# A change to a kernel

A Trainium2 kernel in raw Bass. Each change is traced through the code before it is run; then its result is given, and at the end why.

## The inputs

From the reference program:

~~~python
kernel_name = 'mk_conv_preact_d2_conv_nchw192_cf5e6d'
~~~

The reference program's inputs, by name, type and shape:

~~~text
x: float32 [16, 192, 56, 56]
L0_conv_Wk: float32 [192, 192]
L0_conv_Wv: float32 [192, 192]
L0_conv_Wr: float32 [192, 192]
L0_conv_Wo: float32 [192, 192]
L0_conv_ln_g: float32 [192]
L0_conv_ln_b: float32 [192]
L0_conv_w_decay: float32 [192]
L0_conv_u: float32 [192]
L1_conv_g1: float32 [192]
L1_conv_b1: float32 [192]
L1_conv_g2: float32 [192]
L1_conv_b2: float32 [192]
L1_conv_W_in_x: float32 [384, 192]
L1_conv_W_in_z: float32 [384, 192]
L1_conv_conv_w_f: float32 [384, 4]
L1_conv_conv_b_f: float32 [384]
L1_conv_W_xproj_f: float32 [44, 384]
L1_conv_W_dt_f: float32 [384, 12]
L1_conv_dt_bias_f: float32 [384]
L1_conv_A_log_f: float32 [384, 16]
L1_conv_D_f: float32 [384]
L1_conv_conv_w_b: float32 [384, 4]
L1_conv_conv_b_b: float32 [384]
L1_conv_W_xproj_b: float32 [44, 384]
L1_conv_W_dt_b: float32 [384, 12]
L1_conv_dt_bias_b: float32 [384]
L1_conv_A_log_b: float32 [384, 16]
L1_conv_D_b: float32 [384]
L1_conv_W_out: float32 [192, 384]
L1_conv_b_out: float32 [192]
~~~

## The kernel

This version passes the check below. Parts that the changes do not touch are left out, as marked.

~~~python
from contextlib import ExitStack
import concourse.bass as bass
from concourse import mybir
F32 = mybir.dt.float32
ALU = mybir.AluOpType
ACT = mybir.ActivationFunctionType
B, C, L = 16, 192, 3136
CP, CJ = 96, 2
T, NC = 448, 7
EJ = 3
NS = 16
R = 12
# ... lines 13 to 18 left out
T1 = T + 1
# ... lines 20 to 27 left out
DECAY, DUBANK, YBANK, WBANK = (0, 2), 4, 5, (6, 7)
class Waits:
    def __init__(self, e):
        self.e, self.at = e, {}
    def wait_ge(self, sem, value):
        if value > self.at.get(sem.num, 0):
            self.e.wait_ge(sem, value)
            self.at[sem.num] = value
# ... lines 36 to 39 left out
def side_schedule():
    pe, act, dve, pool, sp = [], [], [], [], []
    def conv(i, e, t):
        if (i, e) == (0, 0):
            dve.append((t, "cd", i, e))
        else:
            pe.append((t, "cv", i, e))
        act.extend([(t + 1.9, "c1", i, e), (t + 2.6, "c2", i, e), (t + 3.2, "c3", i, e), (t + 3.9, "c4", i, e)])
        dve.append((t + 4.6, "xc", i, e))
    def step_size(i, e, t):
        pe.append((t, "t", i, e))
        act.extend([(t + 1, "t1", i, e), (t + 2, "t2", i, e), (t + 2.6, "t3", i, e)])
        dve.append((t + 2.9, "td", i, e))
# ... lines 53 to 56 left out
    def project(i, t, u, v):
        pe.append((t, "xp", i, 0))
        act.append((t + v, "p1", i, 0))
# ... lines 60 to 68 left out
    def gate(i, e, t):
        pe.append((t, "z", i, e))
        act.extend([(t + 2, "z1", i, e), (t + 2.7, "z2", i, e), (t + 3.3, "z3", i, e), (t + 4, "z4", i, e)])
        pool.append((t + 4.8, "g", i, e))
    for i in range(NI):
        s = CHUNK[i][0]
# ... lines 75 to 87 stand in the diff
                act.append((t + u + 1.2, "xe", i, e))
                conv(i, e, t + v)
            project(i, t + 15.6, (1.2, 1.7, 4.7), 1.2)
        else:
            sp += [(t - 8, "xl", i, 0), (t + 9, "nl", i, 0)]
# ... lines 93 to 99 left out
            for k in range(CJ):
                o = t + 2 * PER + (6.4, 7.9)[k]
                pe.append((o, "o", i, k))
                dve.append((o + 1.5, "ou", i, k))
# ... lines 104 to 114 left out
    sp.append((PER * NC, "pl", NI - 1, 0))
    dve += [(PER * (i + 2) + 12 if i < NI - 2 else Q - 9, "st", CHUNK[i][1], 0) for i in range(NC, NI - 1)]
    dve += [(PER * 9 + 20, "st", 0, 0), (Q - 8.5, "ga", 0, 0), (Q - 6.5, "gb", 0, 0), (Q - 2.5, "gd", 0, 0)]
    pe += [(Q - 7.5, "gm", 0, 0), (Q - 4.5, "gv", 0, 0), (Q - 1.5, "gw", 0, 0), (Q + 0.2, "oa", NI - 1, 0),
           (Q + 0.3, "oa", NI - 1, 1), (Q + 9, "gk", 0, 0)]
# ... lines 120 to 126 stand in the diff
        banks = WBANK if t >= -10 else [*WBANK, 0, 1, 2, 3]
        b = banks[k % len(banks)] if t < -10 else min(banks, key=lambda n: until.get(n, -99))
        until[b] = release[name, i, e]
        jobs[name, i, e] = (k, b, used.get(b, 0))
        used[b] = used.get(b, 0) + 1
        if t < -10:
            first = dict(used)
    jobs["cv", 0, 0] = (None, DUBANK, 0)
# ... lines 135 to 145 left out
def build(nc, d, ctx):
    def sb(name, shape, dt=F32):
        return ctx.enter_context(nc.sbuf_tensor(name, shape, dt))
    def sem(name):
        return ctx.enter_context(nc.semaphore(name))
# ... lines 151 to 156 stand in the diff
    wuv = sb("wuv", [128, 2, 4])
    outb = sb("outb", [CP, CJ])
    bout = sb("bout", [CP, CJ])
    half = sb("half", [128, 1])
    wx = sb("wx", [CP, CJ, 384])
    wz = sb("wz", [CP, CJ, 384])
    vec1 = sb("vec1", [CP, 4, CJ])
    wout = sb("wout", [128, EJ, C])
    bxz = sb("bxz", [128, 3, EJ])
    xpw = [sb(f"xpw{s}", [128, EJ, 64]) for s in range(2)]
    wdt = [sb(f"wdt{s}", [R + 1, 384]) for s in range(2)]
    Am = [sb(f"A{s}", [128, 2 * EJ, NP]) for s in range(2)]
    rep = sb("rep", [128, 128])
    diag = sb("diag", [128, EJ, 4, 128])
    skipd = sb("skipd", [128, 2, EJ, 128])
    zero = sb("zero", [128, EJ, 3])
    vece = [sb(f"vece{s}", [128, 4, EJ]) for s in range(2)]
    tap = sb("tap", [128, 2, EJ * 4])
    mv = sb("mv", [CP, CJ, 2])
    gs = sb("gs", [CP, 6, CJ])
    st = sb("st", [CP, CJ, NC, 6])
    eps = sb("eps", [128, 1])
    x1 = sb("x1", [CP, CJ, L])
# ... lines 180 to 186 stand in the diff
    s_last = sem("last_x_stored")
    cd = nc.dram_tensor("bc_rows", (2, 2 * NS, T), F32, kind="Internal").ap()
    nd = nc.dram_tensor("x_normed", (NC, CP, CJ, T), F32, kind="Internal").ap()
    xd = nc.dram_tensor("x_projected", (NC + 1, 128, EJ, T), F32, kind="Internal").ap()
    dd = nc.dram_tensor("taps", (2, 128, EJ, 4, 128), F32, kind="Internal").ap()
# ... lines 192 to 194 left out
    loads = [
        (ident, d["c_ident"]), (grp, d["c_grp"]), (rep, d["c_rep"]), (ones, d["c_ones"]),
        (w0[:, :, 0:C], d["wk"]), (w0[:, :, C:2 * C], d["wv"]), (w0[:, :, 2 * C:3 * C], d["wr"]),
        (wo[0], d["wo0"]), (wo[1], d["wo1"]), (lnv, d["lnv"]), (wuv[:, :, 0:2], d["wuv"]), (bout, d["b_out"]),
        (wx, d["wx"]), (wz, d["wz"]), (vec1, d["vec1"]), (wout, d["wout"]),
    ]
    for s in range(2):
# ... lines 202 to 207 stand in the diff
    s_ws, s_wm = sem("first_stats"), sem("first_mean")
    s_wz, s_wg, s_wd = sem("zero_set"), sem("taps_built"), sem("taps_stored")
    all_w = 16 * len(loads)
    class Norm:
        def __init__(self, ph, banks):
            self.v, self.t, self.a = sem(ph + "_stat_vec"), sem(ph + "_stat_sum"), sem(ph + "_stat_exp")
            self.pm, self.pv = (ps[0:CP, b, 0:CJ] for b in banks)
        def vector(self, e, w, base):
            w.wait_ge(self.t, 1)
            e.tensor_tensor(gs[:, 0, :], mv[:, :, 0], self.pm, ALU.subtract).then_inc(self.v, 1)
            w.wait_ge(self.v, base + 1)
            e.tensor_tensor(gs[:, 1, :], gs[:, 0, :], gs[:, 0, :], ALU.mult).then_inc(self.v, 1)
# ... lines 220 to 222 left out
            e.tensor_scalar(gs[:, 3, :], self.pv, 1e-5, None, ALU.add, ALU.bypass).then_inc(self.v, 1)
            w.wait_ge(self.a, 2)
            e.scalar_tensor_tensor(gs[:, 5, :], self.pm, -1.0, gs[:, 4, :], ALU.mult, ALU.mult).then_inc(self.v, 1)
# ... lines 226 to 231 left out
        def scalar(self, e, w, base):
            w.wait_ge(self.v, base + 4)
            e.activation(gs[:, 3, :], gs[:, 3, :], ACT.Ln).then_inc(self.a, 1)
            w.wait_ge(self.a, 1)
            e.activation(gs[:, 4, :], gs[:, 3, :], ACT.Exp, scale=-0.5).then_inc(self.a, 1)
    b_v0, b_t0, b_a0, b_ws, b_bm, b_bi, b_k = (sem("b_" + k) for k in (
        "stat_vec", "stat_sum", "stat_exp", "scaled", "bias_sum", "bias", "k"))
# ... lines 239 to 241 left out
    def product(e, b, m, s, t):
        f, r = chunk_of(s), chunk_of(NC - 1 - s)
        o = C * m
        for i in range(CJ):
            last = dict(start=i == 0, stop=i == 1)
            if t == 0:
                k = e.matmul(ps[:, b, 0:T], ws[:, i, o:o + 128], f[:, i, :], **last)
            if t == 1:
                k = e.matmul(ps[:, b, 0:T], ws[:, i, o:o + 128], rev(r[:, i, :], 1), **last)
            if t == 2:
                e.matmul(ps[0:64, b, 0:T], ws[:, i, o + 128:o + C], f[:, i, :], **last)
                k = e.matmul(ps[64:128, b, 0:T], ws[:, i, o + 128:o + C], rev(r[:, i, :], 1), **last)
        return k
    class Before:
# ... lines 256 to 263 left out
        def centre(self, b):
            self.e.tensor_tensor(gs[:, 0, :], mv[:, :, 0], ps[0:CP, b, 0:CJ], ALU.subtract).then_inc(b_v0, 1)
        def square(self):
            self.w.wait_ge(b_v0, 3)
            self.e.activation(gs[:, 1, :], gs[:, 0, :], ACT.Square).then_inc(b_a0, 1)
# ... lines 269 to 272 left out
        def root(self, b):
            e, w = self.e, self.w
            w.wait_ge(b_t0, 1)
            e.activation(gs[:, 3, :], ps[0:CP, b, CJ:2 * CJ], ACT.Ln, bias=eps[0:CP, :]).then_inc(b_a0, 1)
            w.wait_ge(b_a0, 2)
            e.activation(gs[:, 4, :], gs[:, 3, :], ACT.Exp, scale=-0.5).then_inc(b_a0, 1)
        def scaled(self):
            self.w.wait_ge(b_a0, 3)
            for i in range(CJ):
                self.e.activation(ws[:, i, :], w0[:, i, :], ACT.Copy, scale=gs[:, 4, i:i + 1]).then_inc(b_ws, 1)
        def shift(self, b):
            e, w = self.e, self.w
            w.wait_ge(b_a0, 3)
            e.scalar_tensor_tensor(gs[:, 5, :], ps[0:CP, b, 0:CJ], -1.0, gs[:, 4, :], ALU.mult, ALU.mult).then_inc(b_v0, 1)
        def bias(self, b):
# ... lines 288 to 301 left out
        def biases(self, b):
# ... lines 303 to 305 left out
            return e.activation(bi[:, 2:4], ps[:, b, 2 * CJ + 2:2 * CJ + 4], ACT.Identity, bias=CLAMP)
# ... lines 307 to 310 left out
    with nc.Block() as blk:
# ... lines 312 to 325 left out
        def _(e):
            e.preload_act_table_set("natural_log_exp_and_others")
            e.wait_ge(s_w, all_w)
            e.activation(wuv[:, :, 2], wuv[:, :, 0], ACT.Exp).then_inc(s_we, 1)
            for s in range(2):
                e.activation(Am[s][:, :, :], Am[s][:, :, :], ACT.Exp).then_inc(s_we, 1)
            e.wait_ge(s_wv, 3)
            e.activation(wuv[:, :, 3], wuv[:, :, 3], ACT.Exp).then_inc(s_we, 1)
# ... lines 334 to 339 left out
        def _(e):
            e.wait_ge(s_w, all_w)
            e.wait_ge(s_we, 1)
            e.tensor_scalar(wuv[:, :, 2], wuv[:, :, 2], -1.0, None, ALU.mult, ALU.bypass).then_inc(s_wv, 1)
# ... lines 344 to 346 left out
            e.tensor_scalar(wuv[:, :, 3], wuv[:, :, 3], 40.0, None, ALU.min, ALU.bypass).then_inc(s_wv, 1)
            e.wait_ge(s_we, 4)
            e.tensor_scalar(wuv[:, :, 3], wuv[:, :, 3], -1.0, None, ALU.add, ALU.bypass)
            e.wait_ge(s_wb, 8)
            e.tensor_copy(outb[:, :], ps[0:CP, 0, 0:CJ])
            e.tensor_copy(bxz[:, 0, :], ps[:, 1, 0:EJ])
            e.tensor_copy(bxz[:, 1, :], ps[:, 2, 0:EJ])
# ... lines 354 to 361 stand in the diff
                e.tensor_scalar(Am[s][:, :, :], Am[s][:, :, :], -1.0, None, ALU.mult, ALU.bypass)
                e.tensor_scalar(vece[s][:, 3, :], vece[s][:, 0, :], CLAMP, None, ALU.add, ALU.bypass)
                for j in range(EJ):
                    e.tensor_scalar(skipd[:, s, j, :], ident[:, :], vece[s][:, 2, j:j + 1], None, ALU.mult, ALU.bypass)
            e.memset(zero[:, :, :], 0.0).then_inc(s_wz, 1)
            for s in (1, 0):
                if not s:
                    e.wait_ge(s_wd, 32)
                for j in range(EJ):
                    for k in range(4):
                        m = e.tensor_scalar(diag[:, j, k, :], ident[:, :], tap[:, s, 4 * j + k:4 * j + k + 1], None,
                                            ALU.mult, ALU.bypass)
# ... lines 374 to 385 left out
        def _(e):
            e.wait_ge(s_w, all_w)
            for o in range(CJ):
                e.matmul(ps[0:CP, 0, o:o + 1], wo[0][:, o * CP:(o + 1) * CP], lnv[:, 1, 0:1], start=True, stop=False)
                e.matmul(ps[0:CP, 0, o:o + 1], wo[1][0:64, o * CP:(o + 1) * CP], lnv[0:64, 1, 1:2], start=False,
                         stop=True).then_inc(s_wb, 1)
            for i, (wt, b) in enumerate(((wx, 1), (wz, 3))):
                for o in range(EJ):
                    for j in range(CJ):
# ... lines 395 to 400 stand in the diff
            p.bias(3)
            p.first_keys()
    at = [0]
    def take(*shape, parts=128, phase=None):
# ... lines 405 to 411 left out
        assert at[0] <= arena_n, at[0]
# ... lines 413 to 428 left out
    Ot = take(6, T1 + 3, phase=1)[:, :, 0:T1]
    s1 = take(2, T1)
    bq = take(3, 2 * T1)
# ... lines 432 to 438 left out
    b_ag, b_in = (sem("b_" + k) for k in ("aggr", "init"))
    b_v, b_kv, b_o, b_ed, b_s2, b_s1, b_eb, b_ea = (sem("b_" + k) for k in
                                                         ("v", "kcopy", "max", "edge", "db", "da", "eb", "ea"))
    b_bv, b_sc, b_dn, b_ca, b_ln, b_iv, b_tn, b_nw, b_y = (sem("b_" + k) for k in
                                                           ("bv", "scan", "dennum", "carry", "ln", "inv", "newt",
                                                            "newton", "y"))
    b_r, b_r1, b_r2, b_r3, b_rg = (sem("b_" + k) for k in ("recept", "rrelu", "rexp", "rln", "gate"))
    b_ha, b_h, b_mn, b_hc, b_sq, b_vr, b_rl, b_rs, b_hn, b_op, b_xo = (
        sem("b_" + k) for k in ("hadd", "h", "mean", "cent", "sq", "var", "rln2", "rsq", "hn", "out", "x"))
    b_hx, b_hv = sem("b_hadd_v"), sem("b_h_v")
    b_xb, b_t, b_xa = sem("b_x_biased"), sem("b_out_scaled"), sem("b_x_added")
    s_sw = [sem(f"y_swapped{s}") for s in range(MID + 1)]
# ... lines 451 to 454 left out
    def atile(u):
        b = 2 * (u % 2)
        return ps[:, b:b + 2, :].rearrange("p a b -> p (a b)")[:, 0:2 * T1]
    def seg(ap):
        return ap.rearrange("p (a b) -> p a b", a=2)[:, :, 1:T1]
# ... lines 460 to 491 left out
    def plan0():
# ... lines 493 to 501 left out
        rounds = {
            MID: dict(mA=14.4, mM=15.2, hc=15.6, sq=15.8, vr=16, rs=16.5, hn=17, o0=17.2, o1=17.9, x0=17.8, x1=18.4),
            MID + 1: dict(mA=18.6, mM=18.7, hc=19.4, sq=19.6, vr=19.7, rs=20.2, hn=20.6, o0=20.8, o1=21.5, x0=23.5, x1=23.77),
            MID + 2: dict(mA=21.2, mM=21.3, hc=22.6, sq=22.8, vr=22.5, rs=23.0, o0=23.3, o1=23.8),
            MID + 3: dict(mA=23.5, mM=23.6, hc=23.81, sq=23.9, vr=24.2, rs=24.3, o0=24.3, o1=24.5)}
        for n, (s, c) in enumerate(CLOSE):
# ... lines 508 to 512 left out
            act += [(r["sq"], "sq", n, 0), (r["rs"], "rs", n, 0)]
# ... lines 514 to 522 left out
    def layer0_vector(e):
        w = Waits(e)
        for k in range(3):
            e.memset(Ot[:, 2 * k, 0:1], -1e38).then_inc(b_in, 1)
            e.memset(bq[:, k, 0:T1 + 1:T1], 0.0).then_inc(b_in, 1)
# ... lines 528 to 530 left out
        def side(g):
            for name, n, k in steps.due(g):
                if name == "h":
# ... lines 534 to 539 left out
                    e.tensor_tensor(a, a, sg[:, m, :], ALU.mult).then_inc(b_hv, 1)
# ... lines 541 to 545 left out
                if name == "hc":
                    w.wait_ge(b_mn, n + 1)
                    e.tensor_tensor(ha, ha, o, ALU.subtract).then_inc(b_hc, 1)
                    e.tensor_tensor(hm, hm, rev(o[late_rows, :], f), ALU.subtract).then_inc(b_hc, 1)
                if name == "hn":
                    w.wait_ge(b_rs, n + 1)
                    e.tensor_tensor(ha, ha, o, ALU.mult).then_inc(b_hn, 1)
                    e.tensor_tensor(hm, hm, rev(o[late_rows, :], f), ALU.mult).then_inc(b_hn, 1)
# ... lines 554 to 559 left out
                if name == "t":
                    w.wait_ge(b_op, nth(n, k) + 1)
                    w.wait_ge(b_rs, n + 1)
                    e.tensor_tensor(tt[:, LAST.index((n, k)), :], half_out(n, k), rd[0:CP, n - 3, :], ALU.mult).then_inc(b_t, 1)
# ... lines 564 to 566 left out
        for U in range(ROUNDS):
            if U < NU:
# ... lines 569 to 574 left out
                e.tensor_tensor_scan(Ot[:, 2 * t + s % 2, 1:T1], wuv[:, h, 2:3].to_broadcast([128, T]),
                                     ps[:, KB, 0:T], Ot[:, 2 * t + 1 - s % 2, T:T1] if s else -1e38, ALU.add,
                                     ALU.max).then_inc(b_o, 1)
            u = U - 2
            if 0 <= u < NU:
# ... lines 580 to 582 left out
                e.scalar_tensor_tensor(both(dn[:, u % 3, :]), seg(bq[:, u % 3, :]), wuv[:, u % 3 // 2, 3:4],
                                       seg(atile(u)), ALU.mult, ALU.add).then_inc(b_dn, 1)
            side(U - 0.5)
            u = U - 1
            if 0 <= u < NU:
# ... lines 588 to 590 left out
                e.scalar_tensor_tensor(bq[:, u % 3, T1 + 1:2 * T1], ps[:, VB, 0:T], bi[:, u % 3 // 2:u % 3 // 2 + 1],
                                       bq[:, u % 3, 1:T1], ALU.add, ALU.mult).then_inc(b_bv, 1)
            u = U - 3
            if 0 <= u < NU:
                t = tn[:, u % 2, :]
                w.wait_ge(b_tn, u + 1)
                e.scalar_tensor_tensor(t, t, 2.0, rc[:, u % 2, :], ALU.subtract, ALU.mult).then_inc(b_nw, 1)
            u = U - 1
            if 0 <= u < NU:
# ... lines 600 to 603 left out
                e.tensor_tensor_scan(atile(u), atile(u), bq[:, u % 3, :], 0.0, ALU.mult, ALU.add).then_inc(b_sc, 1)
# ... lines 605 to 611 left out
    def layer0_tensor(e):
# ... lines 613 to 618 left out
        def side(g):
            for name, n, k in steps.due(g):
# ... lines 621 to 642 left out
                if name == "mM":
                    gated(w, s)
                    for m in two:
                        rows, f = late(m)
                        e.matmul(stat(m), ones[rows, :], rev(ys[rows, 3 * s + 2, :], f), start=False,
                                 stop=True).then_inc(b_mn, 1)
                if name == "vr":
                    for m in two:
                        w.wait_ge(b_sq, 2 * m + 1)
                        e.matmul(stat(m), ones[:, :], sq[:, 2 * (m % 2), :], start=True, stop=False)
                    for m in two:
                        rows, f = late(m)
                        w.wait_ge(b_sq, 2 * m + 2)
                        e.matmul(stat(m), ones[rows, :], rev(sq[rows, 2 * (m % 2) + 1, :], f), start=False,
# ... lines 657 to 689 left out
    def layer0_scalar(e):
# ... lines 691 to 696 left out
        def side(g):
            for name, n, k in steps.due(g):
                o = ps[:, JB[n % 2], 0:T] if name in ("r1", "r2") else stat(n)
                if name == "r1":
                    w.wait_ge(b_r, n + 1)
                    e.activation(o, o, ACT.Relu, bias=bi[:, 2 + GATES[n][0] // 2:3 + GATES[n][0] // 2]).then_inc(b_r1, 1)
                    w.wait_ge(b_r1, n + 1)
                    e.activation(o, o, ACT.Exp, scale=-1.0, bias=CLAMP).then_inc(b_r2, 1)
                if name == "r2":
                    w.wait_ge(b_r2, n + 1)
                    e.activation(o, o, ACT.Ln, bias=1.0).then_inc(b_r3, 1)
                    w.wait_ge(b_r3, n + 1)
                    e.activation(sg[:, n, :], o, ACT.Exp, scale=-1.0, bias=half[:, :]).then_inc(b_rg, 1)
                if name in ("sq", "rs"):
                    s, c = CLOSE[n]
                    rows, f = late(n)
                if name == "sq":
                    w.wait_ge(b_hc, 2 * n + 2)
                    w.wait_ge(b_vr, n - 1)
                    e.activation(sq[:, 2 * (n % 2), :], ys[:, 3 * c, :], ACT.Square).then_inc(b_sq, 1)
                    e.activation(sq[rows, 2 * (n % 2) + 1, :], ys[rows, 3 * s + 2, :], ACT.Square).then_inc(b_sq, 1)
                if name == "xb":
# ... lines 719 to 721 left out
                    e.activation(x1[:, k, ch(c)], chunk_of(c)[:, k, :], ACT.Identity, bias=outb[:, k:k + 1]).then_inc(b_xb, 1)
                if name == "rs":
                    w.wait_ge(b_vr, n + 1)
                    e.activation(o, o, ACT.Ln, bias=eps[:, :]).then_inc(b_rl, 1)
                    w.wait_ge(b_rl, n + 1)
                    e.activation(rd[:, n - 3, :] if n > 2 else o, o, ACT.Exp, scale=-0.5).then_inc(b_rs, 1)
        copy(0)
        for U in range(ROUNDS):
            u = U - 2
            if 0 <= u < NU:
                w.wait_ge(b_dn, u + 1)
                w.wait_ge(b_nw, u - 1)
                e.activation(rc[:, u % 2, :], dn[:, u % 3, 0:T], ACT.Ln).then_inc(b_ln, 1)
                w.wait_ge(b_ln, u + 1)
                e.activation(rc[:, u % 2, :], rc[:, u % 2, :], ACT.Exp, scale=-1.0).then_inc(b_iv, 1)
# ... lines 737 to 739 left out
            if U < NU:
                s, t = divmod(U, 3)
                if U + 3 < NU:
                    w.wait_ge(b_o, U + 1)
                    w.wait_ge(b_s1, U - 2)
                    e.activation(Ot[:, 2 * t + 1 - s % 2, 0:1], Ot[:, 2 * t + s % 2, T:T1], ACT.Copy).then_inc(b_ed, 1)
                w.wait_ge(b_s2, U + 1)
                b = bq[:, t, 1:T1]
                e.activation(b, b, ACT.Exp).then_inc(b_eb, 1)
                w.wait_ge(b_s1, U + 1)
                w.wait_ge(b_dn, U - 1)
                e.activation(both(atile(U)), s1[:, U % 2, :].unsqueeze(1).to_broadcast([128, 2, T1]), ACT.Exp,
                             bias=wuv[:, t // 2, 2:3]).then_inc(b_ea, 1)
            u = U - 1
            if 0 <= u < NU - 3:
                w.wait_ge(b_sc, u + 1)
                e.activation(bq[:, u % 3, 0:T1 + 1:T1], atile(u)[:, T:2 * T1:T1], ACT.Copy).then_inc(b_ca, 1)
            side(U)
    def layer0_pool(e):
        w = Waits(e)
        steps = Steps(plan0_pool)
        def side(g):
            for name, s, k in steps.due(g):
# ... lines 763 to 777 left out
                e.tensor_tensor(a, a, sg[:, m, :], ALU.mult).then_inc(b_h, 1)
        for U in range(ROUNDS):
            if U < NU:
# ... lines 781 to 784 left out
                e.tensor_tensor(bq[:, t, 1:T1], kk[:, U % 2, :], Ot[:, 2 * t + s % 2, 1:T1],
                                ALU.subtract).then_inc(b_s2, 1)
# ... lines 787 to 789 left out
                e.tensor_tensor(s1[:, U % 2, 1:T1], Ot[:, 2 * t + s % 2, 0:T], Ot[:, 2 * t + s % 2, 1:T1],
                                ALU.subtract).then_inc(b_s1, 1)
            u = U - 2
            if 0 <= u < NU:
                w.wait_ge(b_iv, u + 1)
                w.wait_ge(b_y, u - 1)
                e.tensor_tensor(tn[:, u % 2, :], dn[:, u % 3, 0:T], rc[:, u % 2, :], ALU.mult).then_inc(b_tn, 1)
            u = U - 3
            if 0 <= u < NU:
                w.wait_ge(b_nw, u + 1)
                e.tensor_tensor(ys[:, u, :], dn[:, u % 3, T:2 * T], tn[:, u % 2, :], ALU.mult).then_inc(b_y, 1)
# ... lines 801 to 808 left out
    nrm = take(2, CJ * T, parts=CP)
    xh = [take(EJ, T + 3) for _ in range(2)]
    xc = take(NXC, T, phase=0)
# ... lines 812 to 818 left out
    bb = take(NB, 2 * T1)
    hh = take(NH, 2 * T1 + 2, phase=0)[:, :, 0:2 * T1]
# ... lines 821 to 826 left out
    tmp = gz[0:CP, :, :]
    plans, jobs, first = side_schedule()
    plan_pe, plan_act, plan_dve, plan_pool, plan_sp = plans
    n1 = Norm("c", (5, 6))
    c_ex, c_rs, c_bv, c_bp, c_sc, c_ca, c_mc, c_sm, c_ya, c_yv = (
        sem("c_" + k) for k in ("decay", "reset", "bprod_v", "bprod_p", "scan", "carry", "mulc", "sum", "yfwd", "ybwd"))
    c_wt, c_cd, c_st = sem("c_job"), sem("c_conv_v"), sem("c_stat")
    c_wf = [sem(f"c_free{b}") for b in range(8)]
    c_ns, c_nc, c_nq, c_nr, c_nm = (sem("c_" + k) for k in ("nsc", "ncen", "nsq", "nrs", "nrm"))
    c_pad, c_xh, c_c1, c_c2, c_c3, c_c4 = (sem("c_" + k) for k in ("pad", "halo", "crel", "cexp", "cln", "csig"))
    c_t1, c_t2, c_t3, c_du, c_dp = (sem("c_" + k) for k in ("tabs", "texp", "tln", "du", "dups"))
    c_z1, c_z2, c_z3, c_z4, c_g = (sem("c_" + k) for k in ("zrel", "zexp", "zln", "zsig", "gate"))
    s_nw, s_xw, s_yw, s_cw, s_dg, s_out = (sem(k) for k in ("n_stored", "xp_stored", "y_stored", "bc_stored",
                                                            "taps_loaded", "x_stored"))
    s_xl, s_nl, s_yl = ([sem(f"{k}{b}") for b in range(2)] for k in ("xp_loaded", "n_loaded", "y_loaded"))
    s_dt, s_du = ([sem(f"{k}{b}") for b in range(n)] for k, n in (("dt_spread", 2 * NR2), ("du_spread", NR2)))
    s_bl, s_cl = ([sem(f"{k}{G}") for G in range(4)] for k in ("b_loaded", "c_loaded"))
    sems1 = [n1.v, n1.t, n1.a, c_ex, c_rs, c_bv, c_bp, c_sc, c_ca, c_mc, c_sm, c_ya, c_yv, c_wt, c_cd, c_st, *c_wf, c_ns, c_nc,
             c_nq, c_nr, c_nm, c_pad, c_xh, c_c1, c_c2, c_c3, c_c4, c_t1, c_t2, c_t3, c_du,
             c_dp, c_z1, c_z2, c_z3, c_z4, c_g, s_nw, s_xw, s_yw, s_cw, s_dg, s_out, *s_xl, *s_nl, *s_yl, *s_dt, *s_du, *s_bl, *s_cl]
    def filled(w, name, i, e=0):
        if (name, i, e) == ("cv", 0, 0):
            w.wait_ge(c_cd, 4)
            return
        w.wait_ge(c_wt, jobs[name, i, e][0] + 1)
    def bank_of(name, i, e=0):
        return jobs[name, i, e][1]
# ... lines 854 to 859 stand in the diff
        return r, i, e, p, CHUNK[i][0]
    def two(ap):
        return ap.rearrange("p (a b) -> p a b", a=2)[:, :, 0:T]
    def decays(q):
        b = DECAY[q % 2]
        return ps[:, b:b + 2, :].rearrange("p a b -> p (a b)")[:, 0:2 * T1]
# ... lines 866 to 877 left out
        w.wait_ge(c_yv, r - EJ * NC)
    def layer1_tensor(e):
        w = Waits(e)
        n1.tensor(e, w, 0)
# ... lines 882 to 888 stand in the diff
            return ps[:, b, 0:T]
        def side(g):
            for name, i, k in steps.due(g):
                s, c = CHUNK[i]
                if name == "dp":
                    r = EJ * i + k
                    freed(w, "cv", 0, 0)
                    w.wait_ge(c_du, r + 1)
                    w.wait_ge(c_bv, NV[NP * r])
                    e.matmul(ps[:, DUBANK, 0:T], rep[64:128, :], du[64:128, r % NDU, :], start=True,
                             stop=True).then_inc(c_dp, 1)
                    continue
                if name == "n1":
# ... lines 902 to 917 stand in the diff
                                     stop=j == 1)
                    m.then_inc(c_wt, 1)
                if name == "cv":
                    if s:
                        w.wait_ge(s_xl[i % 2], 32 * ((i - NC) // 2 + 1))
                        w.wait_ge(s_dg, 16)
                    else:
                        freed(w, "x", i, k)
# ... lines 926 to 928 left out
                    for q in range(4):
                        h = 3 - q if s else q
                        m = e.matmul(o, diag[:, k, q, :], xh[i % 2][:, k, h:h + T], start=q == 0, stop=q == 3)
                    m.then_inc(c_wt, 1)
                if name == "xp":
                    o = job(name, i, k)
                    for j in range(EJ):
                        r = EJ * i + j
                        freed(w, "cv", i, j)
                        m = e.matmul(o[0:64, :], xpw[s][:, j, :], xc[:, r % NXC, :], start=j == 0, stop=j == EJ - 1)
                    m.then_inc(c_wt, 1)
                if name == "t":
                    freed(w, "xp", i)
                    o = job(name, i, k)
                    e.matmul(o, wdt[s][:, k * 128:(k + 1) * 128], res[0:R + 1, :], start=True, stop=True).then_inc(c_wt, 1)
                if name == "z":
                    w.wait_ge(s_nl[i % 2], 16 * ((i - NC) // 2 + 1))
                    o = job(name, i, k)
                    for j in range(CJ):
                        m = e.matmul(o, wz[:, j, k * 128:(k + 1) * 128], nrm[:, i % 2, j * T:j * T + T], start=j == 0,
                                     stop=j == 1)
                    m.then_inc(c_wt, 1)
                if name == "gm":
                    job(name, i, k)
                    before.mean(bank_of("gm", 0)).then_inc(c_wt, 1)
                if name == "gv":
                    before.variance(bank_of("gm", 0))
                if name == "gw":
                    before.bias(bank_of("gm", 0))
# ... lines 958 to 972 left out
                if not i:
                    busy(e, *behind.get((name, k), (0, 0)))
        side(-10)
        for g in range(-2, Q + LAG):
            q = g - LAG
            if 0 <= q < Q:
                r, i, k, p, s = pair(q)
                y = ps[:, YBANK, 0:T]
                if p == 0:
                    y_free(w, r)
                    freed(w, "cv", i, k)
                    e.matmul(y, skipd[:, s, k, :], xc[:, r % NXC, :], start=True, stop=False)
                if s and p == NP - 1:
                    w.wait_ge(s_yl[i % 2], 16 * ((i - NC) // 2 + 1))
                    e.matmul(y, ident[:, :], yf[:, k, :], start=False, stop=False)
                if p % 2:
                    w.wait_ge(c_mc, q + 1)
                    for a in range(2):
                        for h in range(2):
                            m = e.matmul(ps[64 * h:64 * h + 64, YBANK, 0:T], rep[:, 0:64],
                                         pr[:, (q - 1 + h) % NPR, a * T:a * T + T], start=False,
                                         stop=p == NP - 1 and a == 1)
                            if a:
                                m.then_inc(c_sm, 1)
            side(g)
# ... lines 998 to 1009 stand in the diff
            for name, i, k in steps.due(g):
                if name == "st":
                    w.wait_ge(s_ld[i], 16)
                    for j in range(CJ):
# ... lines 1014 to 1019 left out
                if name == "gb":
                    filled(w, "gm", 0)
                    before.centre(bank_of("gm", 0))
                    continue
                if name == "gd":
                    before.shift(bank_of("gm", 0))
# ... lines 1026 to 1047 stand in the diff
                    for q in range(4):
                        h, g = xh[0][:, k, q:q + T], tap[:, 0, 4 * k + q:4 * k + q + 1]
                        w.wait_ge(c_cd, q)
                        if not q:
                            e.tensor_scalar(o, h, g, None, ALU.mult, ALU.bypass).then_inc(c_cd, 1)
                        else:
                            e.scalar_tensor_tensor(o, h, g, o, ALU.mult, ALU.add).then_inc(c_cd, 1)
                if name == "xc":
                    w.wait_ge(c_c4, r + 1)
                    b = bank_of("cv", i, k)
                    o = xc[:, r % NXC, :]
                    e.scalar_tensor_tensor(o, ps[:, b, 0:T], vece[s][:, 0, k:k + 1], o, ALU.add,
                                           ALU.mult).then_inc(c_wf[b], 1)
                if name == "td":
                    w.wait_ge(c_t3, r + 1)
                    b = bank_of("t", i, k)
                    o = dt[:, r % NDT, :]
                    e.scalar_tensor_tensor(o, ps[:, b, 0:T], 0.0, o, ALU.max, ALU.add).then_inc(c_wf[b], 1)
                if name == "ye":
# ... lines 1067 to 1069 left out
                    if i > NC:
                        filled(w, "o", i - 1, CJ - 1)
                    e.tensor_tensor(gy[:, k, :], gz[:, k, :], ps[:, YBANK, 0:T], ALU.mult).then_inc(c_yv, 1)
                if name == "ou":
                    filled(w, "o", i, k)
                    b = bank_of("o", i, k)
                    x = x1[:, k, ch(c)]
                    e.scalar_tensor_tensor(x, ps[0:CP, b, 0:T], bout[:, k:k + 1], x, ALU.add,
                                           ALU.add).then_inc(c_wf[b], 1)
        def product(q):
# ... lines 1080 to 1083 left out
            e.tensor_tensor(two(bb[:, q % NB, :]), ps[:, DUBANK, 0:T].unsqueeze(1).to_broadcast([128, 2, T]),
                            br[:, p - 1:p + 1, :], ALU.mult).then_inc(c_bv, 1)
        def scan(q):
# ... lines 1087 to 1093 left out
            e.tensor_tensor_scan(rev(hh[:, q % NH, 0:W2], s), rev(decays(q)[:, 0:W2], s), rev(bb[:, q % NB, 0:W2], s),
                                 car[:, 2 * k + p % 2, n:n + 1] if i % NC else 0.0, ALU.mult, ALU.add).then_inc(c_sc, 1)
# ... lines 1096 to 1103 left out
    def layer1_scalar(e):
        w = Waits(e)
        n1.scalar(e, w, 0)
        steps = Steps(plan_act)
        before = Before(e, w)
        def side(g):
            for name, i, k in steps.due(g):
# ... lines 1111 to 1115 left out
                if name == "ge":
                    before.root(bank_of("gm", 0))
# ... lines 1118 to 1121 left out
                if name == "gi":
                    before.biases(bank_of("gm", 0)).then_inc(c_wf[bank_of("gm", 0)], 1)
                    continue
                if name == "ns":
                    w.wait_ge(n1.v, 5)
                    if i > 1:
                        filled(w, "x", i - 2, EJ - 1)
                        w.wait_ge(s_nw, 16 * (i - 1))
                    for j in range(CJ if i else 1):
# ... lines 1131 to 1148 stand in the diff
                        filled(w, "cv", i - 2, EJ - 1)
                    e.activation(xh[i % 2][:, :, 0:3], xh[(i - 1) % 2][:, :, T:T + 3], ACT.Copy).then_inc(c_xh, 1)
                if name == "xe":
                    filled(w, "x", i, k)
                    b = bank_of("x", i, k)
                    if i > 1:
                        filled(w, "cv", i - 2, EJ - 1)
                        w.wait_ge(s_xw, 16 * (i - 1))
                    e.activation(xh[i % 2][:, k, 3:T + 3], ps[:, b, 0:T], ACT.Identity,
                                 bias=bxz[:, 0, k:k + 1]).then_inc(c_wf[b], 1)
                if name == "c1":
                    filled(w, "cv", i, k)
# ... lines 1161 to 1163 left out
                    e.activation(xc[:, r % NXC, :], ps[:, bank_of("cv", i, k), 0:T], ACT.Relu,
                                 bias=vece[s][:, 3, k:k + 1]).then_inc(c_c1, 1)
                if name == "c2":
                    o = xc[:, r % NXC, :]
                    w.wait_ge(c_c1, r + 1)
                    e.activation(o, o, ACT.Exp, scale=-1.0, bias=CLAMP).then_inc(c_c2, 1)
                if name == "c3":
                    o = xc[:, r % NXC, :]
                    w.wait_ge(c_c2, r + 1)
                    e.activation(o, o, ACT.Ln, bias=1.0).then_inc(c_c3, 1)
                if name == "c4":
                    o = xc[:, r % NXC, :]
                    w.wait_ge(c_c3, r + 1)
                    e.activation(o, o, ACT.Exp, scale=-1.0).then_inc(c_c4, 1)
                if name == "p1":
                    filled(w, "xp", i)
                    b = bank_of("xp", i)
                    if i:
                        w.wait_ge(s_cw, 16 * i)
                        filled(w, "t", i - 1, EJ - 1)
                    e.activation(res[0:64, :], ps[0:64, b, 0:T], ACT.Identity, bias=ident[0:64, R:R + 1]).then_inc(c_wf[b], 1)
                if name == "t1":
                    filled(w, "t", i, k)
                    o = ps[:, bank_of("t", i, k), 0:T]
# ... lines 1188 to 1191 left out
                if name == "t2":
                    o = dt[:, r % NDT, :]
                    w.wait_ge(c_t1, r + 1)
                    e.activation(o, o, ACT.Exp, scale=-1.0).then_inc(c_t2, 1)
                if name == "t3":
                    o = dt[:, r % NDT, :]
                    w.wait_ge(c_t2, r + 1)
                    e.activation(o, o, ACT.Ln, bias=1.0).then_inc(c_t3, 1)
                if name == "ye":
                    w.wait_ge(c_sm, NP * (r + 1))
                    w.wait_ge(s_yw, 16 * i)
                    e.activation(gy[:, k, :], ps[:, YBANK, 0:T], ACT.Copy).then_inc(c_ya, 1)
                if name == "z1":
                    filled(w, "z", i, k)
# ... lines 1206 to 1212 stand in the diff
                    n = EJ * (i - NC) + k
                    o = ps[:, bank_of("z", i, k), 0:T]
                    w.wait_ge(c_z1, n + 1)
                    e.activation(o, o, ACT.Exp, scale=-1.0, bias=CLAMP).then_inc(c_z2, 1)
                if name == "z3":
                    n = EJ * (i - NC) + k
                    o = ps[:, bank_of("z", i, k), 0:T]
                    w.wait_ge(c_z2, n + 1)
                    e.activation(o, o, ACT.Ln, bias=1.0).then_inc(c_z3, 1)
                if name == "z4":
                    n = EJ * (i - NC) + k
                    b = bank_of("z", i, k)
                    w.wait_ge(c_z3, n + 1)
                    w.wait_ge(c_g, n)
                    e.activation(zs[:, :], ps[:, b, 0:T], ACT.Exp, scale=-1.0).then_inc(c_wf[b], 1)
        def decay(q):
            r, i, k, p, s = pair(q)
            spread(w, s_dt, 2 * (r % NR2) + p % 2, r)
            if q < 2:
                for b in range(4):
                    w.wait_ge(c_wf[b], first.get(b, 0))
            w.wait_ge(c_sc, q - 1)
            for a in range(2):
                n = p - p % 2 + a
                e.activation(two(decays(q))[:, a, :], dt2[:, r % NR2, p % 2, :], ACT.Exp,
                             scale=Am[s][:, 2 * k + p % 2, n:n + 1]).then_inc(c_ex, 1)
        def reset(q):
# ... lines 1240 to 1244 left out
            e.activation(bb[:, q % NB, T:T1], car[:, 2 * k + p % 2, n:n + 1] if i % NC else zero[:, 0, 0:1],
                         ACT.Copy).then_inc(c_rs, 1)
        def carry(q):
# ... lines 1248 to 1251 left out
            e.activation(car[:, 2 * k + p % 2, n:n + 2], h[:, 0:T1 + 1:T1] if s else h[:, T - 1:W2:T1],
# ... lines 1253 to 1262 left out
    def layer1_pool(e):
        for q in sems0:
            e.sem_clear(range(q.num, q.num + 1))
        w = Waits(e)
        steps = Steps(plan_pool)
# ... lines 1268 to 1279 stand in the diff
                    w.wait_ge(c_dp, r - NDU + 1)
                    spread(w, s_du, (r - NDU) % NR2, r - NDU)
                    e.tensor_tensor(du[:, r % NDU, :], dt[:, r % NDT, :], xc[:, r % NXC, :],
                                    ALU.mult).then_inc(c_du, 1)
                if name == "g":
                    freed(w, "z", i, k)
                    e.tensor_tensor(gz[:, k, :], gz[:, k, :], zs[:, :], ALU.mult).then_inc(c_g, 1)
        def product(q):
# ... lines 1288 to 1291 left out
            e.tensor_tensor(two(bb[:, q % NB, :]), du2[:, r % NR2, :].unsqueeze(1).to_broadcast([128, 2, T]),
                            br[:, p:p + 2, :], ALU.mult).then_inc(c_bp, 1)
        def output(q):
# ... lines 1295 to 1298 left out
            e.tensor_tensor(pr[:, q % NPR, :].rearrange("p (a b) -> p a b", a=2), two(hh[:, q % NH, :]),
                            cr[:, p - p % 2:p - p % 2 + 2, :], ALU.mult).then_inc(c_mc, 1)
# ... lines 1301 to 1308 left out
    def layer1_sync(e, xnext, xout):
        w = Waits(e)
        for name, i, k in Steps(plan_sp).due(Q + 200):
            if name == "dg":
                filled(w, "cv", NC - 1 if i else NI - 1, EJ - 1)
                e.dma_start(diag[:, :, :, :], dd[i]).then_inc(s_dg, 16)
                continue
            if name == "pl":
                e.dma_start(x0[:, :, :], xnext[:, :, ch(0)]).then_inc(s_ld[0], 16)
# ... lines 1318 to 1324 stand in the diff
                if i - 2 >= NC:
                    filled(w, "z", i - 2, EJ - 1)
                else:
                    filled(w, "x", i - 2, EJ - 1)
                e.dma_start(nrm[:, i % 2, :].rearrange("p (j t) -> p j t", j=CJ), nd[c]).then_inc(s_nl[i % 2], 16)
            if name == "xw":
                for j in range(EJ):
                    freed(w, "x", i, j)
                e.dma_start(xd[c], xh[i % 2][:, :, 3:T + 3]).then_inc(s_xw, 16)
            if name == "xl":
                w.wait_ge(s_xw, 16 * NC)
                filled(w, "cv", i - 2, EJ - 1)
                if i - 1 < NC:
                    w.wait_ge(c_xh, NC - 1)
                e.dma_start(xh[i % 2][:, :, 0:T], xd[c]).then_inc(s_xl[i % 2], 16)
                e.dma_start(xh[i % 2][:, :, T:T + 3], xd[c + 1][:, :, 0:3]).then_inc(s_xl[i % 2], 16)
            if name == "cw":
                freed(w, "xp", i)
# ... lines 1343 to 1361 left out
            if name in ("dd", "de"):
                r = EJ * i + k
                h = int(name == "de")
                freed(w, "t", i, k)
# ... lines 1366 to 1384 left out
            if name == "out":
                freed(w, "o", i, 0)
                freed(w, "o", i, 1)
# ... lines 1388 to 1420 left out
def kernel(**inputs):
# ... lines 1422 to 1426 left out
    def wt(a, p):
# ... lines 1428 to 1434 left out
    arrays = {
# ... lines 1436 to 1438 left out
        "c_grp": np.kron(np.eye(CP // 6), np.ones((6, 6)) / 6).astype(np.float32),
        "c_ones": np.full((128, 128), 1.0 / C, np.float32),
        "wk": wt(v[l0 + "Wk"], CP), "wv": wt(v[l0 + "Wv"], CP),
        "wr": wt(v[l0 + "Wr"], CP), "wo0": np.ascontiguousarray(v[l0 + "Wo"].T[0:128]),
# ... lines 1443 to 1446 left out
        "wx": wt(v[l1 + "W_in_x"], CP), "wz": wt(v[l1 + "W_in_z"], CP),
        "vec1": cols([l1 + "g1", l1 + "b1", l1 + "g2", l1 + "b2"], CP),
        "wout": wt(v[l1 + "W_out"], 128),
    }
    for s, sfx in enumerate("fb"):
        w = wt(v[l1 + "W_xproj_" + sfx], 128)
        xp = np.zeros((128, EJ, 64), np.float32)
        xp[:, :, 0:R] = w[:, :, 0:R]
        xp[:, :, 32:64] = w[:, :, R:]
        arrays[f"xpw{s}"] = xp
# ... lines 1457 to 1469 left out
~~~

## The check

Each version is built for the chip and then run in the instruction-level simulator with its race detector on. The run must end, and the outputs must be finite and agree with the reference within bounds. A version can fail by a data race, a semaphore race, a deadlock, NaN or inf, wrong values, a read of memory that it has not written, or a refusal by the build. The simulator fills memory that was never written with NaN and refuses most reads of bytes that still belong to an earlier tile. The race detector takes semaphore waits and drains, with what follows from them, as order. Queue order serves between TensorE's matmuls and transposes, except in the row-tile case below; on another engine it does not order a compute instruction's write after an earlier compute instruction's read, whatever the distance. It also counts as data races, when nothing orders them, two engines on one PSUM bank and 32-partition quadrant, reads included; two matmuls from different row tiles of one tiling mode into one bank and quadrant; and two Pool instructions in which different Q7 cores both read or both write the same 16 partitions, the cores being counted from each operand's start partition. A wait on an engine's compute instruction covers its earlier compute instructions. Most reads of SBUF or PSUM bytes last written under another tensor's name are refused, padding included.

## Change 1, to the kernel above

~~~diff
--- before.py
+++ after.py
@@ -75,13 +75,10 @@
         t = PER * (i - 1) - 2.5 * (i > 1) if i else -60
         if not s:
             act += [(t - 1.7, "ns", i, 0)]
-            dve += [(t + 1.0, "nc", i, 0)]
-            pe += [(t - 0.2, "n1", i, 0), (t + 2.1, "n2", i, 0)]
-            act += [(t + 1.9, "nq", i, 0), (t + 3.0, "nr", i, 0), (t + 4.6, "xh", i, 0)]
-            if i:
-                pool += [(t + 3.4, "nm", i, 0)]
-            else:
-                dve += [(t + 1.9, "nq", i, 0), (t + 3.4, "nm", i, 0)]
+            pe += [(t - 0.2, "n1", i, 0), (t - 0.1, "n1", i, 1), (t + 2.1, "n2", i, 0)]
+            act += [(t + 1.2, "nq", i, 0), (t + 3.0, "nr", i, 0), (t + 4.6, "xh", i, 0)]
+            act += [(t + 1.21, "nq", i, 1)]
+            dve += [(t + 3.4, "nm", i, 0)]
             sp += [(t + 5, "nw", i, 0), (t + 8, "xw", i, 0)]
             for e, (u, v) in enumerate(((4.2, 6.4), (4.3, 8.6 if i > 1 else 7.4), (6.2, 11))):
                 pe.append((t + u, "x", i, e))
@@ -120,7 +117,7 @@
     act += [(Q - 5.5, "gq", 0, 0), (Q - 3.5, "ge", 0, 0), (Q - 3.4, "gs", 0, 0), (Q - 0.5, "gi", 0, 0)]
     plans = [sorted(p, key=lambda a: a[0]) for p in (pe, act, dve, pool, sp)]
     jobs, used, until = {}, {}, {}
-    last = dict(n1="nc", n2="nr", x="xe", cv="xc", xp="p1", t="td", z="z4", o="ou", gm="gi")
+    last = dict(n1="nq", n2="nm", x="xe", cv="xc", xp="p1", t="td", z="z4", o="ou", gm="gi")
     read = {(name, i, e): t for p in plans[1:4] for t, name, i, e in p}
     release = {(name, i, e): read.get((last.get(name), i, e)) for _, name, i, e in plans[0]}
     for k, (t, name, i, e) in enumerate(a for a in plans[0] if a[1] not in ("dp", "gv", "gw", "gk", "oa")):
@@ -151,6 +148,7 @@
     ident = sb("ident", [128, 128])
     grp = sb("grp", [CP, CP])
     ones = sb("ones", [128, 128])
+    cen = sb("cen", [CP, 2, CP])
     w0 = sb("w0", [CP, CJ, 3 * C])
     wo = [sb(f"wo{k}", [128, C]) for k in range(2)]
     lnv = sb("lnv", [128, 2, 2])
@@ -180,7 +178,7 @@
     x0 = sb("x0", [CP, CJ, T])
     ws = sb("ws", [CP, CJ, 3 * C])
     bi = sb("bi", [128, 4])
-    arena_n = 36800
+    arena_n = 36608
     arena = sb("arena", [128, arena_n])
     ps = ctx.enter_context(nc.psum_tensor("ps", [128, 8, 512], F32))
     s_ld = [sem(f"x_loaded{c}") for c in range(NC)]
@@ -202,6 +200,7 @@
         loads += [(xpw[s], d[f"xpw{s}"]), (wdt[s], d[f"wdt{s}"]), (Am[s], d[f"alog{s}"]),
                   (vece[s][:, 0:3, :], d[f"vece{s}"]), (tap[:, s, :], d[f"tap{s}"])]
     s_w = sem("weights_loaded")
+    s_wc = sem("weights_scaled")
     s_we = sem("weights_exp")
     s_wv = sem("weights_vec")
     s_wb = sem("weights_bias")
@@ -354,8 +353,14 @@
             e.tensor_scalar(bxz[:, 2, :], ps[:, 2, 0:EJ], CLAMP, None, ALU.add, ALU.bypass)
             for j in range(CJ):
                 e.tensor_scalar(wo[j][:, :], wo[j][:, :], lnv[:, 0, j:j + 1], -1.0, ALU.mult, ALU.mult)
-                e.tensor_scalar(wx[:, j, :], wx[:, j, :], vec1[:, 0, j:j + 1], None, ALU.mult, ALU.bypass)
-                e.tensor_scalar(wz[:, j, :], wz[:, j, :], vec1[:, 2, j:j + 1], None, ALU.mult, ALU.bypass)
+                e.tensor_scalar(wx[:, j, :], wx[:, j, :], vec1[:, 0, j:j + 1], None, ALU.mult, ALU.bypass).then_inc(s_wc, 1)
+                e.tensor_scalar(wz[:, j, :], wz[:, j, :], vec1[:, 2, j:j + 1], None, ALU.mult, ALU.bypass).then_inc(s_wc, 1)
+            e.tensor_tensor(cen[:, 0, :], ident[0:CP, 0:CP], ones[0:CP, 0:CP], ALU.subtract)
+            e.tensor_scalar(cen[:, 1, :], ones[0:CP, 0:CP], -1.0, None, ALU.mult, ALU.bypass)
+            e.wait_ge(s_wb, 10)
+            for j in range(CJ):
+                e.tensor_tensor(wx[:, j, :], wx[:, j, :], ps[0:CP, 6, 0:384], ALU.subtract)
+                e.tensor_tensor(wz[:, j, :], wz[:, j, :], ps[0:CP, 7, 0:384], ALU.subtract)
             e.memset(eps[:, :], 1e-5)
             e.memset(half[:, :], -0.6931471805599453)
             for s in range(2):
@@ -395,6 +400,11 @@
                         m = e.matmul(ps[:, 1 + i, o:o + 1], wt[:, j, o * 128:(o + 1) * 128], vec1[:, b, j:j + 1],
                                      start=j == 0, stop=j == 1)
                     m.then_inc(s_wb, 1)
+            e.wait_ge(s_wc, 2 * CJ)
+            for wt, b in ((wx, 6), (wz, 7)):
+                for j in range(CJ):
+                    m = e.matmul(ps[0:CP, b, 0:384], ones[0:CP, 0:CP], wt[:, j, :], start=j == 0, stop=j == 1)
+                m.then_inc(s_wb, 1)
             p = Before(e, e)
             p.mean(3).then_inc(s_wm, 1)
             p.variance(3)
@@ -854,6 +864,9 @@
     def freed(w, name, i, e=0):
         _, b, k = jobs[name, i, e]
         w.wait_ge(c_wf[b], k + 1)
+    def normed(w, i):
+        w.wait_ge(c_nm, i + 1)
+        freed(w, "n2", i)
     def pair(q):
         r, p = divmod(q, NP)
         i, e = divmod(r, EJ)
@@ -882,7 +895,7 @@
         before = Before(e, w)
         busy(e, 2, DUBANK)
         steps = Steps(plan_pe)
-        behind = {("n1", 0): (2, DUBANK), ("n2", 0): (3, DUBANK), ("cv", 2): (3, YBANK), ("xp", 0): (1, YBANK)}
+        behind = {("n1", 1): (2, DUBANK), ("n2", 0): (3, DUBANK), ("cv", 2): (3, YBANK), ("xp", 0): (1, YBANK)}
         def job(name, i, k):
             _, b, n = jobs[name, i, k]
             w.wait_ge(c_wf[b], n)
@@ -902,16 +915,18 @@
                     w.wait_ge(c_ns, 2 * i + 2)
                     o = job(name, i, k)
                     for j in range(CJ):
-                        m = e.matmul(o[0:CP, :], ones[0:CP, 0:CP], nrm[:, i % 2, j * T:j * T + T], start=j == 0, stop=j == 1)
+                        m = e.matmul(o[0:CP, :], cen[:, int(j != k), :], nrm[:, i % 2, j * T:j * T + T], start=j == 0,
+                                     stop=j == 1)
                     m.then_inc(c_wt, 1)
                 if name == "n2":
-                    w.wait_ge(c_nq, 2 * i + 2)
+                    freed(w, "n1", i, 0)
+                    freed(w, "n1", i, 1)
                     o = job(name, i, k)
                     for j in range(CJ):
                         m = e.matmul(o[0:CP, :], ones[0:CP, 0:CP], tmp[:, j, :], start=j == 0, stop=j == 1)
                     m.then_inc(c_wt, 1)
                 if name == "x":
-                    w.wait_ge(c_nm, 2 * i + 2)
+                    normed(w, i)
                     o = job(name, i, k)
                     for j in range(CJ):
                         m = e.matmul(o, wx[:, j, k * 128:(k + 1) * 128], nrm[:, i % 2, j * T:j * T + T], start=j == 0,
@@ -998,12 +1013,12 @@
         side(Q + 200)
     def layer1_vector(e):
         w = Waits(e)
+        for b in DECAY:
+            e.memset(ps[:, b, T:T1], 0.0)
         w.wait_ge(n1.v, n1.vector(e, w, 0))
         e.tensor_scalar(nrm[:, 0, T:2 * T], x1[:, 1, ch(0)], gs[:, 4, 1:2], gs[:, 5, 1:2], ALU.mult,
                         ALU.add).then_inc(c_ns, 1)
         e.memset(xh[0][:, :, 0:3], 0.0).then_inc(c_pad, 1)
-        for b in DECAY:
-            e.memset(ps[:, b, T:T1], 0.0)
         steps = Steps(plan_dve)
         before = Before(e, w)
         def side(g):
@@ -1026,22 +1041,12 @@
                     continue
                 s, c = CHUNK[i]
                 r = EJ * i + k
-                if name == "nc":
-                    filled(w, "n1", i)
-                    b = bank_of("n1", i)
-                    o = nrm[:, i % 2, 0:T]
-                    e.tensor_tensor(o, o, ps[0:CP, b, 0:T], ALU.subtract).then_inc(c_nc, 1)
-                    o = nrm[:, i % 2, T:2 * T]
-                    e.tensor_tensor(o, o, ps[0:CP, b, 0:T], ALU.subtract).then_inc(c_wf[b], 1)
-                if name == "nq":
-                    freed(w, "n1", i)
-                    o = nrm[:, i % 2, T:2 * T]
-                    e.tensor_tensor(tmp[:, 1, :], o, o, ALU.mult).then_inc(c_nq, 1)
                 if name == "nm":
-                    w.wait_ge(c_nr, i + 1)
+                    w.wait_ge(c_nr, 2 * i + 2)
+                    b = bank_of("n2", i)
                     for j in range(CJ):
                         o = nrm[:, i % 2, j * T:j * T + T]
-                        e.tensor_tensor(o, o, tmp[:, 2, :], ALU.mult).then_inc(c_nm, 1)
+                        e.tensor_tensor(o, o, ps[0:CP, b, 0:T], ALU.mult).then_inc(c_wf[b] if j else c_nm, 1)
                 if name == "cd":
                     freed(w, "x", i, k)
                     o = ps[:, DUBANK, 0:T]
@@ -1131,18 +1136,17 @@
                         e.activation(nrm[:, i % 2, j * T:j * T + T], x1[:, j, ch(c)], ACT.Identity,
                                      scale=gs[:, 4, j:j + 1], bias=gs[:, 5, j:j + 1]).then_inc(c_ns, 1)
                 if name == "nq":
-                    freed(w, "n1", i)
-                    w.wait_ge(c_nc, i + 1)
-                    w.wait_ge(c_nm, 2 * i)
-                    for j in range(CJ if i else 1):
-                        e.activation(tmp[:, j, :], nrm[:, i % 2, j * T:j * T + T], ACT.Square).then_inc(c_nq, 1)
+                    filled(w, "n1", i, k)
+                    if i:
+                        filled(w, "n2", i - 1)
+                    b = bank_of("n1", i, k)
+                    e.activation(tmp[:, k, :], ps[0:CP, b, 0:T], ACT.Square).then_inc(c_wf[b], 1)
                 if name == "nr":
                     filled(w, "n2", i)
-                    b = bank_of("n2", i)
-                    rs = tmp[:, 2, :]
-                    e.activation(rs, ps[0:CP, b, 0:T], ACT.Ln, bias=eps[0:CP, :]).then_inc(c_wf[b], 1)
-                    freed(w, "n2", i)
-                    e.activation(rs, rs, ACT.Exp, scale=-0.5).then_inc(c_nr, 1)
+                    o = ps[0:CP, bank_of("n2", i), 0:T]
+                    e.activation(o, o, ACT.Ln, bias=eps[0:CP, :]).then_inc(c_nr, 1)
+                    w.wait_ge(c_nr, 2 * i + 1)
+                    e.activation(o, o, ACT.Exp, scale=-0.5).then_inc(c_nr, 1)
                 if name == "xh" and i:
                     freed(w, "x", i - 1, EJ - 1)
                     if i > 1:
@@ -1206,7 +1210,7 @@
                     o = ps[:, bank_of("z", i, k), 0:T]
                     if i > NC:
                         w.wait_ge(c_yv, EJ * (i - 1 - NC) + k + 1)
-                    w.wait_ge(c_nm, 2 * NC)
+                    filled(w, "n2", NC - 1)
                     e.activation(gz[:, k, :], o, ACT.Identity, bias=bxz[:, 1, k:k + 1])
                     e.activation(o, o, ACT.Relu, bias=bxz[:, 2, k:k + 1]).then_inc(c_z1, 1)
                 if name == "z2":
@@ -1268,12 +1272,6 @@
         def side(g):
             for name, i, k in steps.due(g):
                 r = EJ * i + k
-                if name == "nm":
-                    w.wait_ge(c_nr, i + 1)
-                    freed(w, "n1", i)
-                    for j in range(CJ):
-                        o = nrm[:, i % 2, j * T:j * T + T]
-                        e.tensor_tensor(o, o, tmp[:, 2, :], ALU.mult).then_inc(c_nm, 1)
                 if name == "du":
                     freed(w, "t", i, k)
                     freed(w, "cv", i, k)
@@ -1318,7 +1316,7 @@
                 continue
             s, c = CHUNK[i]
             if name == "nw":
-                w.wait_ge(c_nm, 2 * i + 2)
+                normed(w, i)
                 e.dma_start(nd[c], nrm[:, i % 2, :].rearrange("p (j t) -> p j t", j=CJ)).then_inc(s_nw, 16)
             if name == "nl":
                 w.wait_ge(s_nw, 16 * NC)
~~~

### Trace

1. Hunks in order.
- Plan: "nc" is gone, "n1" has two jobs (e=0,1), "nq" runs on ACT for both, "nm" on DVE for every i.
- `last`: n1 is released by "nq", n2 by "nm".
- `cen` [96,2,96] is added; `arena_n` goes from 36800 to 36608; `s_wc` is added.
- Setup DVE: increments on `s_wc`, `cen` built, wx and wz reduced by banks 6 and 7.
- Setup PE: four matmuls into banks 6 and 7, `s_wb` to 10.
- `normed` is added; `behind` is keyed on ("n1",1).
- PE n1 uses `cen`, n2 waits on both n1 releases, x uses `normed`.
- DVE: DECAY memsets move first, nc and nq go, nm multiplies by PSUM.
- ACT: nq squares PSUM, nr works in place in PSUM, z1 waits for n2 of chunk 6.
- Pool loses nm; SP "nw" uses `normed`.

2. Arithmetic. For k=0, n1 gives (I − 1/C)x0 − (1/C)x1, which is x0 − mean; `int(j != k)` swaps the roles for k=1. Squares summed through `ones` give the variance, and nr gives exp(−0.5·ln(var+eps)). nm scales the uncentred nrm, so x and z need centred weights: W − (1/C)·11ᵀW. Setup computes exactly that, since `ones[0:CP, 0:CP]` against wt[:, 0] and wt[:, 1] accumulates the column mean over 192 rows. Both x and the stored nd used by z are uncentred, and both wx and wz are corrected. The values agree.

3. Setup counts. `s_wb` gets 2 from outb and 6 from bxz, hence 8, then 10. DVE scales after 8, raising `s_wc` to 4; PE waits `2 * CJ` = 4, multiplies, and DVE waits for 10 before subtracting. The bias matmuls read raw wx before 8, so the scaling does not disturb them. There is no cycle: PE's wait needs only DVE instructions ahead of DVE's wait for 10. DVE's own writes of wx come back through PE, which orders them.

4. Could a later setup matmul overwrite bank 6 or 7 before DVE reads it? `p.mean(3)` and `p.variance(3)` use bank 3. The banks in `first_keys` are not printed, but it needs `ws`, which follows `root` and thus `square`, which waits for `b_v0` ≥ 3, of which `centre` supplies one on DVE. Centre needs a mean that PE issues after these matmuls. The DVE lines that issue it are left out; the printed ones up to diag hold none. No conflict is visible.

5. Space. `cen` takes 2·96·4 = 768 bytes per partition; the arena gives back 192·4 = 768. The sum is unchanged. Whether every `take` fits in 36608 is asserted, but several takes are left out, so that total cannot be formed. One semaphore is added, and `c_nc` and `c_nq` stay allocated unused.

6. The moved memsets write column 448 of banks 0 and 2. With six banks before −10, chunk 0 gets n1: 6 and 7, n2: 0, x: 1, 2, 3, then cv(0,1): 6. So n2 now writes bank 0, where the Trainium skill's PSUM page makes two engines on one bank and quadrant a collision. Is it ordered? n2 waits for both nq, which wait for n1, which waits `c_ns` ≥ 2. ACT supplies one increment for i=0 and DVE's `tensor_scalar` the other, after the memsets. The move closes it. Against the start of the layer, n1's statistics use banks 5 and 6 and `busy` bank 4. The layer boundary is left out; pool's opening clear of `sems0` needs every engine done with layer 0.

7. nrm and tmp, chunk 0. nm overwrites nrm that n1's matmuls read: nm waits `c_nr` ≥ 2, ACT's Ln waited for n2, and n2 follows n1 on PE. DVE's own earlier write of nrm's second half is covered through `c_ns`, PE and ACT. For i>0, nq writes tmp after `filled(w, "n2", i - 1)`, so the previous reader is done. z1 writes gz, which shares tmp's bytes, after n2 of chunk 6. The old tmp[:, 2] reader no longer exists.

8. nr in place: Ln takes `c_nr` to 2i+1, Exp waits for that and makes 2i+2; DVE waits for 2i+2. For i=6 these are 13 and 14. nm's j=0 increments `c_nm` and j=1 `c_wf[b]`; `normed` waits for both. The bank's next PE job waits for the latter, after Ln, Exp and both reads. Every job increments its bank once, and the next writer waits for that count, so no increment is ambiguous. nm has one PSUM input on VectorE; nr writes fp32; both are legal.

9. Does two-at-once n1 deadlock? From −10 only banks 6 and 7 serve. Taking NP = 8 from Am's shape, PER = 24. Chunk 1 has t=0 and, if `project` adds u to its time, t(1,2) runs at 20.3 with ACT t3 at 22.9 and td at 23.2. Chunk 2 has t=21.5: n1 at 21.3 and 21.4, nq at 22.7 and 22.71, ahead of t3 on ACT. If n1(2,1) took t(1,2)'s bank, ACT would wait in nq for n1, n1 for td, td for t3 behind nq.

10. The chooser takes the smallest `until`. n1(2,0) takes the other bank (t(1,1) released near 20.2), leaving it until 22.7. For n1(2,1) the choice is 22.7 against 23.2, so it takes n1(2,0)'s bank and waits only for nq(2,0). n2 at 23.6 sees 22.71 and 23.2 and takes the same bank. No cycle forms. A middle chunk, i=3, has the last td 0.8 before t, ahead of n1 at −0.2. The last forward chunk, i=6, is alike.

11. Removed waits. `c_nc`, the DVE nq and pool nm go together with their accesses. ns still waits for x of i−2 and `s_nw`; nl waits for `s_nw` and x, and x waited for both nm. decay's `first` is recomputed, so bank 0 includes nm's release.

12. Nothing printed fails. The riskiest new access is n2 in bank 0 beside DVE's memset, closed by `w.wait_ge(c_ns, 2 * i + 2)`; next is the bank choice of step 10. The residue is the unprinted arena sum and layer boundary. The forecast is a pass.

Verdict before the run: it passes the check (chance of passing: 83 in 100).

### Result

The version passed the check. It also gave the right result on a Trainium2 chip.

## Why change 1 passed

A near version failed with a data race:

~~~text
PsumBankConflict: PSUM bank conflict (core 0): PE WRITE(ps) and the earlier DVE WRITE(ps) both use PSUM bank 0, partitions 0-31, and nothing orders them: the earlier instruction is DVE instruction #250 and engine PE is only synchronized with DVE instructions through #248.
Prior Instruction I-7755 : DVE Memset out=[dt.float32@ps_set+448:[[4096, 128], [1, 1]]] mode=Const constant=0 
Current Instruction I-10532 :  PE Matmult wait:S[c_free7]>=1 out=[dt.float32@ps_set:[[4096, 96], [1, 448]]] in=[dt.float32@arena_set+32750:[[36608, 96], [1, 448]], dt.float32@ones_set:[[128, 96], [1, 96]]] start_tensor_calc=True stop_tensor_calc=False tile_size=(128, 128) tile_position=(0, 0) 
~~~

From that version to this one:

~~~diff
--- before.py
+++ after.py
@@ -1014,10 +1014,10 @@
     def layer1_vector(e):
         w = Waits(e)
+        for b in DECAY:
+            e.memset(ps[:, b, T:T1], 0.0)
         w.wait_ge(n1.v, n1.vector(e, w, 0))
         e.tensor_scalar(nrm[:, 0, T:2 * T], x1[:, 1, ch(0)], gs[:, 4, 1:2], gs[:, 5, 1:2], ALU.mult,
                         ALU.add).then_inc(c_ns, 1)
         e.memset(xh[0][:, :, 0:3], 0.0).then_inc(c_pad, 1)
-        for b in DECAY:
-            e.memset(ps[:, b, T:T1], 0.0)
         steps = Steps(plan_dve)
         before = Before(e, w)
~~~

The weak point is PSUM bank 0. With two "n1" jobs at chunk 0, banks 6 and 7 go to "n1" and bank 0 goes to "n2", so "n2", where the first "x" stood before, now writes columns 0 to 447 of a bank whose column 448 VectorE clears with `e.memset(ps[:, b, T:T1], 0.0)`. Disjoint columns do not help: the rule, from the stated check and the Trainium skill's PSUM page, is that two engines on one bank and 32-partition quadrant must be ordered.

Here the memsets stand before the `tensor_scalar` that increments `c_ns`. "n1" waits `w.wait_ge(c_ns, 2 * i + 2)`; at chunk 0 that value of 2 needs ScalarE's one increment and VectorE's one. A wait on an engine's compute instruction covers its earlier compute instructions, so both memsets are done before "n1", and "n2" follows on the same engine.

In the near version the memsets come after that `tensor_scalar` and the `xh[0]` memset. Its message fits exactly: VectorE is known only through #248, the bank 0 Memset is #250, and the Matmult reads `arena_set` and `ones_set` and writes bank 0, which is chunk 0's "n2". Its printed `S[c_free7]>=1` is the second "n1" release, which ScalarE gives and which says nothing of the later memset. The hunk moves that memset ahead of the awaited increment.

The trace in hindsight. Step 6 decided it: it put "n2" in bank 0, saw the clash with the memset, and closed it by the `c_ns` count of 2. The message confirms bank 0 and, with `S[c_free7]`, bank 7 for an "n1" job. 

Steps 9 and 10 rested on a guess: "Taking NP = 8 from Am's shape", whose print shows only `NP`, and on step times in left-out lines; the pass shows that no deadlock occurs, not those times. Step 4 leaned on the unprinted `first_keys`, and step 5 on unprinted `take` calls; the build shows that the arena assertion holds. The layer boundary left open in step 6 raised no race.

To carry over. When a change shifts which PSUM bank a job gets, list every other engine's access to that bank, reads and one-time memsets of spare columns included, and check that each one that comes before the new matmul precedes the increment the new matmul, or an earlier one on its queue, waits for, or is ordered before it in another way, and that each later one is ordered after it.
